# A change to a kernel

A Trainium2 kernel in raw Bass. Each change is traced through the code before it is run; then its result is given, and at the end why.

## The inputs

From the reference program:

~~~python
kernel_name = 'mk_gnn_ffn_d4_gnn_r8_0a086c'
~~~

The reference program's inputs, by name, type and shape:

~~~text
x: float32 [2500, 256]
src: int32 [42500]
dst: int32 [42500]
edge_attr_64: float32 [42500, 64]
L0_gnn_We: float32 [64, 256]
L0_gnn_be: float32 [256]
L0_gnn_W: float32 [256, 256]
L0_gnn_b: float32 [256]
L0_gnn_gamma: float32 [256]
L0_gnn_beta: float32 [256]
L0_ffn_Wr: float32 [256, 8]
L0_ffn_br: float32 [8]
L0_ffn_W1: float32 [8, 256, 256]
L0_ffn_b1: float32 [8, 256]
L0_ffn_g1: float32 [8, 256]
L0_ffn_be1: float32 [8, 256]
L0_ffn_m1: float32 [8, 256]
L0_ffn_v1: float32 [8, 256]
L0_ffn_W2: float32 [8, 256, 256]
L0_ffn_b2: float32 [8, 256]
L0_ffn_g2: float32 [8, 256]
L0_ffn_be2: float32 [8, 256]
L0_ffn_m2: float32 [8, 256]
L0_ffn_v2: float32 [8, 256]
L0_ffn_Wo: float32 [8, 256, 256]
L0_ffn_bo: float32 [8, 256]
L1_gnn_W: float32 [256, 256]
L1_ffn_router_w1: float32 [256, 128]
L1_ffn_router_b1: float32 [128]
L1_ffn_router_w2: float32 [128, 6]
L1_ffn_router_b2: float32 [6]
L1_ffn_expert_w1: float32 [6, 256, 256]
L1_ffn_expert_b1: float32 [6, 256]
L1_ffn_expert_w2: float32 [6, 256, 256]
L1_ffn_expert_b2: float32 [6, 256]
L1_ffn_expert_w3: float32 [6, 256, 256]
L1_ffn_expert_b3: float32 [6, 256]
L2_gnn_W1: float32 [256, 256]
L2_gnn_b1: float32 [256]
L2_gnn_W2: float32 [256, 256]
L2_gnn_att_src: float32 [256]
L2_gnn_att_dst: float32 [256]
L2_gnn_b2: float32 [256]
L2_ffn_W_gat: float32 [256, 16]
L2_ffn_att_src: float32 [4, 4]
L2_ffn_att_dst: float32 [4, 4]
L2_ffn_b_gat: float32 [16]
L2_ffn_ln_gamma: float32 [16]
L2_ffn_ln_beta: float32 [16]
L2_ffn_W1: float32 [4, 256, 512]
L2_ffn_b1: float32 [4, 512]
L2_ffn_W2: float32 [4, 512, 256]
L2_ffn_b2: float32 [4, 256]
L2_ffn_edge_index: int32 [2, 131072]
L3_gnn_W: float32 [256, 256]
L3_ffn_router_w: float32 [8, 256]
L3_ffn_w1: float32 [8, 256, 256]
L3_ffn_b1: float32 [8, 256]
L3_ffn_w2: float32 [8, 256, 256]
L3_ffn_b2: float32 [8, 256]
~~~

## The kernel

This version passes the check below. Parts that the changes do not touch are left out, as marked.

~~~python
from contextlib import ExitStack, contextmanager
import concourse.bass as bass
from concourse import mybir
F32 = mybir.dt.float32
I32 = mybir.dt.int32
ALU = mybir.AluOpType
ACT = mybir.ActivationFunctionType
AX = mybir.AxisListType.X
ds = bass.ds
N, D = 2500, 256
P, T = 125, 20
E1, K1 = 42500, 340
E2, K2, P2 = 131072, 1024, 128
ED = 64
CH = 500
NC = N // CH
HALF = N // 2
JH = T // 2
PAIRS = N * N
BIG = 1e30
# ... lines 21 to 26 left out
GR = 4
SUPER = 4
# ... lines 29 to 32 left out
def build(nc, a, out):
    ctx = ExitStack()
    with ctx:
        def sb(name, shape, dt=F32):
            return ctx.enter_context(nc.sbuf_tensor(name, shape, dt))
        def dram(name, shape, dt=F32):
            return nc.dram_tensor(name, shape, dt, kind="Internal").ap()
# ... lines 40 to 43 left out
        def sem(name):
            if name.startswith(ACROSS):
                if name not in sems:
                    sems[name] = ctx.enter_context(nc.semaphore(name))
                return sems[name]
            names = sems.setdefault(here[0], [])
            if name not in names:
                names.append(name)
            return local[names.index(name)]
        X = sb("X", [P, T, D])
        Y = sb("Y", [P, 5280])
        XT = sb("XT", [128, 2, N])
        ROWS = sb("ROWS", [128, 8, N])
        WORK = sb("WORK", [128, 10240])
        IDENT = sb("IDENT", [128, 128])
# ... lines 59 to 67 left out
        TMP = [sb(f"TMP{i}", [P, T, 8]) for i in range(3)]
# ... lines 69 to 75 left out
        COLS = sb("COLS", [128, 6, 16])
        BO = sb("BO", [8, D])
        PS = ctx.enter_context(nc.psum_tensor("PS", [128, 8, 512], F32))
# ... lines 79 to 83 left out
        pairs1 = dram("pairs1", [PAIRS + 128 * SUPER, 1])
        pairs2 = [dram(f"pairs2_{c}", [PAIRS + 128 * SUPER, 1]) for c in range(2)]
        SPARES = sb("SPARES", [128, SUPER])
        def rows_of(table):
            return table[0:PAIRS, :].rearrange("(t p n) o -> t p (n o)", p=P, n=N)
        def blocks_of(table):
            return table[0:PAIRS, :].rearrange("(t p q m) o -> q p t (m o)", p=P, q=T, m=P)
# ... lines 91 to 98 left out
        def hold(eng, name, value):
            eng.wait_ge(sem(name), value)
            if not isinstance(value, int):
                eng.sem_inc(sem(f"tick_{eng.engine.value}"), 1)
        class Steps:
            def __init__(self, eng, name):
                self.eng, self.name, self.base, self.k = eng, name, 0, 0
            def go(self, ins):
                ins.then_inc(sem(self.name), 1)
                self.k += 1
            def wait(self, but=0):
                hold(self.eng, self.name, self.base + (self.k - but))
            def step(self, ins):
                self.go(ins)
                self.wait()
            @contextmanager
            def loop(self, count, each):
                start = self.base + self.k
                with self.eng.Fori(0, count) as i:
                    self.base, self.k = i * each + start, 0
                    yield i
                    assert self.k == each, (self.k, each)
                self.base, self.k = start + count * each, 0
        def stage_end(eng):
            n = ends[eng.engine.value] = ends.get(eng.engine.value, 0) + 1
            here[0] = n
            eng.drain().then_inc(sem("stage_done"), 1)
            if eng.engine.value == "SP":
                eng.wait_ge(sem("stage_done"), 4 * n)
                eng.sem_clear(range(local[0].num, local[-1].num + 1)).then_inc(sem("stage_go"), 1)
            eng.wait_ge(sem("stage_go"), n)
            eng.drain()
        LOADED = 32
        LANES = (slice(0, 112), slice(112, P))
        def spread(sp, name, dst, src):
            for lanes in LANES:
                sp.dma_start(dst[lanes], src[lanes], allow_slow_non_contiguous=True).then_inc(sem(name), 16)
        class Loads:
            def __init__(self, sp, name):
                self.sp, self.name, self.n = sp, name, 0
            def spread(self, dst, src):
                spread(self.sp, self.name, dst, src)
                self.n += LOADED
            def __call__(self, dst, src):
                self.sp.dma_start(dst, src, allow_slow_non_contiguous=True).then_inc(sem(self.name), 16)
                self.n += 16
            def wait(self):
                self.sp.wait_ge(sem(self.name), self.n)
        def flat(t, a0, *shape):
            n = 1
            for s in shape:
                n *= s
            v = t[:, a0:a0 + n]
            if len(shape) == 2:
                v = v.rearrange("p (a b) -> p a b", b=shape[1])
            if len(shape) == 3:
                v = v.rearrange("p (a b c) -> p a b c", b=shape[1], c=shape[2])
            return v
# ... lines 157 to 159 left out
        T_W = flat(WORK, 9728, 2, 256)
        def turn_dve(dve, s, put, evac=None):
# ... lines 162 to 167 left out
            def round_out(i):
                for u in range(TU if evac else 0):
                    hold(dve, s + "_prod", i * TU + (u + TU + 1))
                    evac(i * TU + u, PS[0:P, TU + u, :]).then_inc(sem(s + "_out"), 1)
# ... lines 172 to 195 left out
        def turn_act(act, s, nb, bs, cols=0, keep=True, evac=None):
# ... lines 197 to 199 left out
            with act.Fori(0, T // TU) as i:
# ... lines 201 to 209 left out
                for u in range(TU if evac else 0):
                    hold(act, s + "_prod", i * TU + (u + TU + 1))
                    evac(i * TU + u, PS[0:P, TU + u, :]).then_inc(sem(s + "_out"), 1)
# ... lines 213 to 251 left out
        def setup_sp(sp):
            load = Loads(sp, "setup_loaded")
# ... lines 254 to 269 left out
            load.wait()
# ... lines 271 to 273 left out
            sp.wait_ge(sem("t0_stored"), LOADED)
# ... lines 275 to 330 left out
        def edges_sp(sp):
            sp.dma_start(WE[0:ED], a["L0_gnn_We"]).then_inc(sem("we_loaded"), 16)
            def group(g, u):
                hold(sp, "edge_prod", g * GR + GR)
                sp.dma_start(EA_T[0:ED, u, :], a["edge_t"][:, ds(g * (GR * P), GR * P)]
                             if not isinstance(g, int) else a["edge_t"][:, 0:GR * P]).then_inc(sem(f"ea_loaded{u}"), 16)
            group(0, 0)
            for table in (pairs1, *pairs2):
                sp.dma_start(table[PAIRS:PAIRS + 128 * SUPER, :].rearrange("(p a) o -> p (a o)", p=64),
                             ZERO[0:64, 0:2 * SUPER]).then_inc(sem("zeroed1" if table is pairs1 else "zeroed2"), 16)
# ... lines 341 to 374 left out
        def step_keys(u, j):
            if j < GR - 1:
                at = slice(SUPER * j, SUPER * (j + 1))
                return COL2[:, u, at], CODE2[:, u, at], BEFORE2, 128
            return COLG[:, u, GR:2 * GR], CODE_P[:, u * GR:(u + 1) * GR], BEFORE1, P
        def edges_pe(pe):
# ... lines 381 to 388 left out
            def group(g, u):
# ... lines 390 to 394 left out
                for j in range(GR):
# ... lines 396 to 404 left out
                    keys, _, _, n = step_keys(u, j)
# ... lines 406 to 414 left out
        def edges_act(act):
            act.sem_inc(sem("msg_ready"), 2)
            act.sem_inc(sem("sum_kept"), 2)
            def group(g, u):
                for j in range(GR):
                    k, b, s = g * GR + j, j % 2, u * GR + j
                    hold(act, "edge_added", k + 2 * GR + 1)
                    act.activation(MSG[0:P, b, 0:D], PS[0:P, 2 + b, 0:D], ACT.Relu).then_inc(sem("msg_ready"), 1)
                    hold(act, "edge_sums", k + 1)
                    hold(act, "rows_in", k + 1)
                    act.activation(SUMMED[0:P, s, :], PS[0:P, 4 + b, 0:AGG], ACT.Copy).then_inc(sem("sum_kept"), 1)
            for_groups(act, group)
            stage_end(act)
        def edges_dve(dve):
# ... lines 429 to 437 left out
            def group(g, u):
                at = ds(g * GR, GR) if not isinstance(g, int) else slice(0, GR)
# ... lines 440 to 497 left out
        SLOTS = 2 * SUPER
# ... lines 499 to 504 left out
        def stage_pairs(pool, u, which, rows, idx, cnt, at, n):
            pool.tensor_copy(SLOT_IDX[0:rows, u, which, 0:n], idx[:, some(at, n)]).then_inc(sem("staged"), 1)
            pool.tensor_copy(SLOT_CNT[0:rows, u, which, 0:n], cnt[:, some(at, n)]).then_inc(sem("staged"), 1)
# ... lines 508 to 511 left out
        def edges_pool(pool):
            pool.sem_inc(sem("rows_in"), 8)
            pool.wait_ge(sem("t0_stored"), LOADED)
            pool.wait_ge(sem("zeroed"), 2 * (LOADED + 16))
            def gather(g, u):
                at = ds(g * GR, GR) if not isinstance(g, int) else slice(g * GR, g * GR + GR)
                hold(pool, "edge_added", g * GR + GR)
                pool.tensor_copy(GIDX[:, u * GR:(u + 1) * GR], SRCI[:, at]).then_inc(sem("gidx"), 1)
# ... lines 520 to 566 left out
        def gin_sp(sp):
            load = Loads(sp, "gin_loaded")
# ... lines 569 to 575 left out
            load.wait()
            stage_end(sp)
        def gin_dve(dve):
# ... lines 579 to 600 left out
            dve.tensor_tensor(COLS[:, 5, 0:2], COLS[:, 2, 0:2], COLS[:, 4, 0:2], ALU.subtract).then_inc(sem("gin_bn"), 1)
            IN = flat(WORK, 0, 2, 2, P)
            dve.wait_ge(sem("gin_relu"), 2)
            with dve.Fori(0, T // 2) as i:
                for u in range(2):
                    hold(dve, "gin_back", i * 2 + (u + 1))
                    dve.tensor_copy(IN[:, u], XT[:, :, ds((i * 2 + u) * P, P)]).then_inc(sem("gin_cut"), 1)
                for u in range(2):
                    hold(dve, "gin_back", i * 2 + (u + 3))
                    dve.tensor_tensor(X[:, ds(i * 2 + u, 1), :], X[:, ds(i * 2 + u, 1), :],
                                      PS[0:P, u, 0:D].unsqueeze(1), ALU.add).then_inc(sem("gin_added"), 1)
# ... lines 612 to 636 left out
        def gin_act(act):
# ... lines 638 to 647 left out
            for m in range(2):
                act.activation(XT[:, m, :], O0[:, m, :], ACT.Relu, bias=COLS[:, 5, m:m + 1],
                               scale=COLS[:, 3, m:m + 1]).then_inc(sem("gin_relu"), 1)
            stage_end(act)
        def pairs_pool(pool):
# ... lines 653 to 655 left out
            def both(i, u):
                at = i * SLOTS
# ... lines 658 to 760 left out
        def experts_act(act, s, E, M1, three, func, scaled=False):
# ... lines 762 to 765 left out
            def nonlinear(dst, src, layer, e, m, M):
                bias = ECOL[:, 2 * layer, ds(e * M + m, 1)]
                scale = ECOL[:, 2 * layer + 1, ds(e * M + m, 1)] if scaled else 1.0
# ... lines 769 to 801 left out
        ECOL = sb("ECOL", [128, 4, 16])
        def gate_bias_sp(sp, s, E, bias):
            sp.dma_start(T_W[0:E, 0, :], a[bias]).then_inc(sem(s + "_bo"), 16)
# ... lines 805 to 826 left out
        def exp_act(act, s, tag, dst, src, scale=1.0):
            act.wait_ge(sem(s + tag + "_in"), 1)
            act.activation(dst, src, ACT.Exp, scale=scale).then_inc(sem(s + tag + "_out"), 1)
# ... lines 830 to 860 left out
        def norm_sp(sp, s, w, wshape, more=()):
            load = Loads(sp, s + "_loaded")
            if w:
                load(T_W[:, :, 0:wshape], w)
            for dst, src in more:
                load(dst, src)
            load.wait()
            stage_end(sp)
# ... lines 869 to 898 left out
        def evac_to(act, dst):
            return lambda t, ps: act.activation(dst[:, ds(t, 1), :], ps[:, 0:dst.shape[-1]].unsqueeze(1), ACT.Copy)
# ... lines 901 to 909 left out
        Y256 = Y[:, 0:T * D].rearrange("p (t d) -> p t d", d=D)
# ... lines 911 to 922 left out
        def zero_banks(pe, banks, done=None):
            for b in banks:
                ins = pe.matmul(PS[0:P, b, :], ZEROS[0:1, 0:P], ZEROS[0:1, :], start=done is None,
                                stop=done is not None, skip_group_check=True)
            if done:
                ins.then_inc(sem(done), 1)
        def sums_of(j):
            return PS[0:P, j // 2, (j % 2) * D:(j % 2 + 1) * D]
        def gcn_pe(pe, s):
            pe.sem_inc(sem(s + "_rows_used"), 2)
            for h in range(2):
# ... lines 934 to 936 left out
                with pe.Fori(0, T // 2) as i:
                    for u in range(2):
                        hold(pe, f"{s}_at{u}", i * LOADED + (h * T // 2 + 1) * LOADED)
                        for j in range(JH):
                            ins = pe.matmul(sums_of(j), AT[0][u][0:P, j * P:(j + 1) * P],
                                            Y256[:, ds(i * 2 + u, 1), :], start=False, stop=False,
                                            skip_group_check=True)
# ... lines 944 to 1014 left out
        def l1f_norm_act(act):
# ... lines 1016 to 1018 left out
            for c in range(NC):
# ... lines 1020 to 1023 left out
                act.activation(LG[:, 4 * c:4 * c + 4, 0:6],
                               PS[0:P, 4 + c % 2, 0:32].rearrange("p (j e) -> p j e", e=8)[:, :, 0:6],
                               ACT.Copy).then_inc(sem("l1f_logits"), 1)
# ... lines 1027 to 1084 left out
        def blocks_sp(sp, s, tables):
            with sp.Fori(0, T // 2) as i:
                for u in range(2):
                    hold(sp, s + "_turned", i * 2 + (u + 1))
                    for c, table in enumerate(tables):
                        spread(sp, f"{s}_blocks{u}", flat(WORK, (2 * c + u) * N, T, P),
                               blocks_of(table)[ds(i * 2 + u, 1)].rearrange("q p t m -> p (q t) m"))
            stage_end(sp)
        def turn_blocks(pe, s, i, u, n_tables):
            hold(pe, f"{s}_blocks{u}", i * (LOADED * n_tables) + LOADED * n_tables)
            hold(pe, s + "_mask", i * 2 + (u + 1))
            for b in range(T):
                ins = turn_block(pe, u, b, n_tables)
            ins.then_inc(sem(s + "_turned"), 1)
        def turn_block(pe, u, b, n_tables):
            for c in range(n_tables):
                ins = pe.matmul(PS[0:P, b // 4, (b % 4) * P:(b % 4 + 1) * P],
                                flat(WORK, (2 * c + u) * N, T, P)[0:P, b, :], IDENT[0:P, 0:P],
                                start=c == 0, stop=c == n_tables - 1)
            return ins
        def mask_act(act, s, i, u, mask):
            hold(act, s + "_turned", i * 2 + (u + 3))
            hold(act, s + "_max", i * 2 + (u + 1))
# ... lines 1108 to 1127 stand in the diff
                for u in range(2):
                    hold(dve, s + "_mask", i * 2 + (u + 2))
# ... lines 1130 to 1136 stand in the diff
        def shifts_dve(dve, s, heads):
            st = Steps(dve, s + "_steps")
            src, dst, mx, r1, r2, own, src02, tmp = (g[:, :, 0:heads] for g in GAT)
# ... lines 1140 to 1142 left out
            st.go(dve.tensor_tensor(r1, dst, mx, ALU.subtract))
            st.go(dve.scalar_tensor_tensor(r2, dst, 0.2, mx, ALU.mult, ALU.subtract))
# ... lines 1145 to 1147 left out
            st.step(dve.tensor_tensor(tmp, tmp, mx, ALU.subtract))
# ... lines 1149 to 1159 left out
        def att_act(act, s, heads, parts, stage_values=None):
# ... lines 1161 to 1176 left out
        def att_dve(dve, s, heads, parts, n_tables, prob, after):
            st = Steps(dve, s + "_steps")
            dve.sem_inc(sem(s + "_prob"), 2 * heads)
# ... lines 1180 to 1207 left out
        def att_pe(pe, s, heads, parts, prob, banks, product, after=None):
            pe.sem_inc(sem(s + "_used"), 2 * heads)
# ... lines 1210 to 1236 left out
        def acc(out_, lhsT, rhs, pe):
            return pe.matmul(out_, lhsT, rhs, start=False, stop=False, skip_group_check=True)
# ... lines 1239 to 1329 left out
        def scores_dve(dve):
# ... lines 1331 to 1333 left out
            spread = lambda v: v.unsqueeze(3).to_broadcast([P, T, 4, 4])
# ... lines 1335 to 1349 left out
            st.step(dve.reciprocal(C20[3][:], C20[2][:]))
# ... lines 1351 to 1353 left out
            st.step(dve.tensor_reduce(LG[:, :, 0:4], HT16.rearrange("p t (h e) -> p t e h", e=4), AX, ALU.add))
# ... lines 1355 to 1357 left out
        def scores_act(act):
            act.wait_ge(sem("l2s_in"), 1)
            act.activation(C20[2][:], C20[1][:], ACT.Sqrt).then_inc(sem("l2s_out"), 1)
            top2_act(act, "l2s")
# ... lines 1362 to 1537 stand in the diff
                act.activation(*max_row(n), ACT.Copy).then_inc(sem("l3r_kept0"), 1)
            stage_end(act)
        def l3_rows_dve(dve):
            for n in range(1, H * NC, 2):
# ... lines 1542 to 1645 stand in the diff
            st = stats_dve(dve, "l3f")
            turn_dve(dve, "l3f", put_norm(dve))
            st.step(dve.tensor_tensor(Y256, X[:], over_last(MEAN[:], D), ALU.subtract))
            st.step(dve.tensor_tensor(Y256, Y256, over_last(RSTD[:], D), ALU.mult))
            st.step(dve.tensor_tensor(X[:], X[:], Y256, ALU.add))
# ... lines 1651 to 1654 left out
        def l3f_norm_act(act):
            stats_act(act, "l3f")
            turn_act(act, "l3f", 2, 128, 8, evac=evac_to(act, LG[:]))
            exp_act(act, "l3f", "_sm", TMP[1][:], TMP[0][:])
            stage_end(act)
        def idle(*engines):
            for eng in engines:
                stage_end(eng)
        w256 = lambda name: a[name].rearrange("(k p) n -> p k n", p=128)
        block = ctx.enter_context(nc.Block())
        @block.sync
        def _(sp):
# ... lines 1667 to 1673 left out
            norm_sp(sp, "l1n", w256("L1_gnn_W"), D)
            sp.wait_ge(sem("pairs_added"), 16 * K1)
            table_sp(sp, "l1g", [pairs1])
            l1f_norm_sp(sp)
            experts_sp(sp, "l1e", 6, 2, ("L1_ffn_expert_w1", "L1_ffn_expert_w2", "L1_ffn_expert_w3"))
            gate_bias_sp(sp, "l1e", 6, "L1_ffn_expert_b3")
            norm_sp(sp, "l2n", w256("L2_gnn_W1"), D, [(ROW[:, 0, :], bcast(a["L2_gnn_b1"], P))])
            table_sp(sp, "l2a", [pairs1])
# ... lines 1682 to 1688 stand in the diff
            l2f_norm_sp(sp)
            idle(sp)
            for c in range(2):
                sp.wait_ge(sem(f"pairs2_added{c}"), 16 * K2 // 2)
            blocks_sp(sp, "l2h", pairs2)
            idle(sp)
            idle(sp)
            att_sp(sp, "l2j", 4, HALVES, pairs2)
            idle(sp)
# ... lines 1698 to 1707 left out
            sp.wait_ge(sem("stored"), LOADED)
        @block.gpsimd
        def _(pool):
# ... lines 1711 to 1715 left out
        def _(act):
# ... lines 1717 to 1725 left out
            idle(act)
            l1f_norm_act(act)
            experts_act(act, "l1e", 6, 2, True, ACT.Relu)
            gate_bias_act(act, "l1e", 6)
            gcn_norm_act(act, "l2n")
# ... lines 1731 to 1743 stand in the diff
            scores_act(act)
# ... lines 1745 to 1751 stand in the diff
            experts_act(act, "l3e", 8, 2, False, ACT.Gelu)
            gate_bias_act(act, "l3e", 8)
        @block.vector
        def _(dve):
# ... lines 1756 to 1765 left out
            experts_dve(dve, "l1e", 6)
            gate_bias_dve(dve, "l1e", 6)
            gcn_norm_dve(dve, "l2n", 1, 2)
# ... lines 1769 to 1781 stand in the diff
            scores_dve(dve)
            experts_dve(dve, "l2e", 4)
# ... lines 1784 to 1792 left out
        def _(pe):
# ... lines 1794 to 1837 left out
    before = np.arange(128)
# ... lines 1839 to 1854 left out
~~~

## The check

Each version is built for the chip and then run in the instruction-level simulator with its race detector on. The run must end, and the outputs must be finite and agree with the reference within bounds. A version can fail by a data race, a semaphore race, a deadlock, NaN or inf, wrong values, a read of memory that it has not written, or a refusal by the build. The simulator fills memory that was never written with NaN and refuses most reads of bytes that still belong to an earlier tile. The race detector takes semaphore waits and drains, with what follows from them, as order. Queue order serves between TensorE's matmuls and transposes, except in the row-tile case below; on another engine it does not order a compute instruction's write after an earlier compute instruction's read, whatever the distance. It also counts as data races, when nothing orders them, two engines on one PSUM bank and 32-partition quadrant, reads included; two matmuls from different row tiles of one tiling mode into one bank and quadrant; and two Pool instructions in which different Q7 cores both read or both write the same 16 partitions, the cores being counted from each operand's start partition. A wait on an engine's compute instruction covers its earlier compute instructions. Most reads of SBUF or PSUM bytes last written under another tensor's name are refused, padding included.

## Change 1, to the kernel above

~~~diff
--- before.py
+++ after.py
@@ -1108,20 +1108,49 @@
             act.activation(mask, PS[0:P, 0:5, 0:CH], ACT.Relu, bias=CONST[0:P, 0:1],
                            scale=-BIG).then_inc(sem(s + "_mask"), 1)
         MASK = [ROWS[0:P, r, :].rearrange("p (c n) -> p c n", n=CH) for r in (4, 6)]
-        MXS = sb("MXS", [P, 40])
+        MXS = sb("MXS", [P, 80])
+        MASK_B = [ROWS[0:P, r, 0:N // 2].bitcast(mybir.dt.bfloat16).rearrange("p (c n) -> p c n", n=CH) for r in (4, 6)]
+        mask_t = dram("mask_t", [T, P, N], mybir.dt.bfloat16)
+        def l2m_sp(sp):
+            def keep(n, i, u):
+                hold(sp, "l2m_mask", n + 2)
+                spread(sp, f"l2m_kept{u}", MASK_B[u].rearrange("p c n -> p (c n)"),
+                       mask_t[ds(n, 1)].rearrange("t p n -> p (t n)") if not isinstance(n, int) else mask_t[n])
+            def load(n, u):
+                hold(sp, "l2m_turned", n + 1)
+                spread(sp, f"l2m_blocks{u}", flat(WORK, u * N, T, P),
+                       blocks_of(pairs1)[ds(n, 1) if not isinstance(n, int) else slice(n, n + 1)]
+                       .rearrange("q p t m -> p (q t) m"))
+            load(0, 0)
+            with sp.Fori(0, T // 2 - 1) as i:
+                load(i * 2 + 1, 1)
+                keep(i * 2, i, 0)
+                load(i * 2 + 2, 0)
+                keep(i * 2 + 1, i, 1)
+            load(T - 1, 1)
+            keep(T - 2, 0, 0)
+            keep(T - 1, 0, 1)
+            for u in range(2):
+                sp.wait_ge(sem(f"l2m_kept{u}"), LOADED * (T // 2 + 1))
+            stage_end(sp)
         def nbmax_pe(pe, s, n_tables):
             pe.sem_inc(sem(s + "_turned"), 2)
             with pe.Fori(0, T // 2) as i:
                 for u in range(2):
                     turn_blocks(pe, s, i, u, n_tables)
             stage_end(pe)
-        def nbmax_act(act, s):
+        def nbmax_act(act, s, masks):
             act.sem_inc(sem(s + "_mask"), 1)
+            if s == "l2m":
+                for u in range(2):
+                    act.sem_inc(sem(f"l2m_kept{u}"), LOADED)
             with act.Fori(0, T // 2) as i:
                 for u in range(2):
-                    mask_act(act, s, i, u, MASK[u])
+                    if s == "l2m":
+                        hold(act, f"l2m_kept{u}", i * LOADED + LOADED)
+                    mask_act(act, s, i, u, masks[u])
             stage_end(act)
-        def nbmax_dve(dve, s, heads):
+        def nbmax_dve(dve, s, heads, masks):
             st = Steps(dve, s + "_steps")
             dve.sem_inc(sem(s + "_max"), 2)
             with st.loop(T // 2, 2 * heads) as i:
@@ -1130,7 +1159,7 @@
                     hold(dve, s + "_max", i * 2 + (u + 2))
                     for h in range(heads):
                         st.step(dve.tensor_tensor_reduce(ROWS[0:P, 5, :], ROWS[0:P, h, :],
-                                                         MASK[u].rearrange("p c n -> p (c n)"), 1.0, -BIG, ALU.subtract, ALU.max, MXS[:, h:h + 1]))
+                                                         masks[u].rearrange("p c n -> p (c n)"), 1.0, -BIG, ALU.subtract, ALU.max, MXS[:, h:h + 1]))
                     dve.tensor_copy(GAT[2][:, ds(i * 2 + u, 1), 0:heads], MXS[:, 0:heads].unsqueeze(1)
                                     ).then_inc(sem(s + "_max"), 1)
             stage_end(dve)
@@ -1362,176 +1391,119 @@
             stage_end(act)
         H, DH = 8, 32
         BF16 = mybir.dt.bfloat16
-        HI, MID, LO = 0, 1, 2
-        SOURCE_PARTS = ((HI, MID, HI), (MID, LO, HI))
-        TARGET_PARTS = ((HI, HI, MID), (MID, HI, LO))
-        MOVES = [sum(v.count(q) for v in TARGET_PARTS) + 4 * sum(v.count(q) for v in SOURCE_PARTS)
-                 for q in (HI, MID, LO)]
-        KR = 3 * DH
-        VW = DH + 1
-        V33 = Y[:, 0:T * H * VW].rearrange("p (t h e) -> p t h e", h=H, e=VW)
-        TARGET = [ROWS[:, 4 * m:4 * m + 4, :].rearrange("p a b -> p (a b)").bitcast(BF16)
-                  .rearrange("p (h n) -> p h n", h=H) for m in range(2)]
-        PART = flat(WORK, 2048, 6000).bitcast(BF16).rearrange("p (q h n) -> p q h n", q=3, h=H)[0:DH]
-        SOURCE = [flat(WORK, 7500 + 1000 * u, 1000).bitcast(BF16).rearrange("p (m h n) -> p m h n", m=2, h=H)
-                  for u in range(2)]
-        MASK3 = (flat(WORK, 5000, NC, CH)[0:P], XT[0:P, 0, :].rearrange("p (c n) -> p c n", n=CH))
+        G4 = H // 2
+        HT = ROWS[:, 0:2, :]
+        NEG_ROW = ROWS[:, 2, :].bitcast(BF16).rearrange("p (m n) -> p m n", m=2)
+        ONES_B, NIDENT_B, IDENT_B = (ROWS[:, 3, 64 * q:64 * q + 64].bitcast(BF16) for q in range(3))
+        ONES_32 = ROWS[0:P, 3, 192:192 + DH]
+        MASK_IN = [flat(WORK, u * (N // 2), N // 2).bitcast(BF16) for u in range(4)]
         MX3 = G
-        source_tiles = dram("source_tiles", [T, KR, 2, H * P], BF16)
-        NEGS = sb("NEGS", [P, KR + T * H * 3], BF16)
-        NEG = [NEGS[:, KR:].rearrange("p (t h q) -> p t h q", h=H, q=3)[:, :, :, q] for q in range(3)]
-        IDENT_B = flat(WORK, 0, 64)[0:P].bitcast(BF16)
+        NEGS = sb("NEGS", [P, 96 + T * H * 3], BF16)
+        NEG = [NEGS[:, 96:].rearrange("p (t h q) -> p t h q", h=H, q=3)[:, :, :, q] for q in range(3)]
+        def group(g, n=DH):
+            return slice(DH * g, DH * g + n)
         def l3_norm_sp(sp):
-            load = Loads(sp, "l3g_loaded")
-            load(T_W, w256("L3_gnn_Wt"))
-            for q in (HI, MID, LO):
-                sp.sem_inc(sem(f"l3g_moved{q}"), 16 * MOVES[q])
-            with sp.Fori(0, NC) as c:
-                for q in (HI, MID, LO):
-                    hold(sp, "l3g_part", c * 6 + (2 * q + 8))
-                    for m in range(2):
-                        for b in range(3):
-                            rows = slice(DH * b, DH * b + DH)
-                            if TARGET_PARTS[m][b] == q:
-                                sp.dma_start(TARGET[m][rows, :, ds(c * CH, CH)], PART[:, q, :, :]
-                                             ).then_inc(sem(f"l3g_moved{q}"), 16)
-                            for j in range(4 if SOURCE_PARTS[m][b] == q else 0):
-                                sp.dma_start(source_tiles[ds(c * 4 + j, 1), rows, m, :].rearrange("t r n -> r (t n)")
-                                             .rearrange("r (h n) -> r h n", h=H), PART[:, q, :, j * P:(j + 1) * P]
-                                             ).then_inc(sem(f"l3g_moved{q}"), 16)
-            for q in (HI, MID, LO):
-                sp.wait_ge(sem(f"l3g_moved{q}"), 16 * MOVES[q] * (NC + 1))
-            stage_end(sp)
+            norm_sp(sp, "l3g", w256("L3_gnn_Wt"), D)
         def l3_norm_dve(dve):
             dve.wait_ge(sem("l3g_loaded"), 16)
             st = stats_dve(dve, "l3g")
-            st.step(dve.memset(V33[:, :, :, DH:VW], 1.0))
+            st.go(dve.memset(ONES_B, 1.0))
+            st.go(dve.memset(ONES_32, 1.0))
+            st.go(dve.memset(NEGS[:, 0:96], 0.0))
+            st.go(dve.tensor_copy(IDENT_B, IDENT[:]))
+            st.step(dve.tensor_scalar(NIDENT_B, IDENT[:], -1.0, None, ALU.mult))
             turn_dve(dve, "l3g", put_norm(dve))
-            with dve.Fori(0, NC) as c:
-                for q in (HI, MID):
-                    for g in range(2):
-                        hold(dve, "l3g_part", c * 6 + (2 * q + g + 7))
-                        dve.tensor_tensor(PS[0:DH, 4 * g:4 * g + 4, 0:CH], PS[0:DH, 4 * g:4 * g + 4, 0:CH],
-                                          PART[:, q, 4 * g:4 * g + 4, :], ALU.subtract).then_inc(sem("l3g_rest"), 1)
             stage_end(dve)
         def l3_norm_pe(pe):
             pe.wait_ge(sem("l3g_loaded"), 16)
             turn_pe(pe, "l3g", 2, 128, D)
             pe.wait_ge(sem("l3g_out"), TU + T)
-            with pe.Fori(0, NC) as c:
-                for h in range(H):
-                    if h % 4 == 0:
-                        hold(pe, "l3g_part", c * 6 + (5 + h // 4))
-                    for k in range(2):
-                        ins = pe.matmul(PS[0:DH, h, 0:CH], T_W[:, k, h * DH:(h + 1) * DH],
-                                        XT[:, k, ds(c * CH, CH)], start=k == 0, stop=k == 1)
-                    if h % 4 == 3:
-                        ins.then_inc(sem("l3g_hp"), 1)
+            for n in range(2 * NC):
+                m, c = n // NC, n % NC
+                if n >= 8:
+                    pe.wait_ge(sem("l3g_h"), n - 7)
+                for k in range(2):
+                    ins = pe.matmul(PS[:, n % 8, 0:CH], T_W[:, k, m * 128:(m + 1) * 128],
+                                    XT[:, k, c * CH:(c + 1) * CH], start=k == 0, stop=k == 1)
+                ins.then_inc(sem("l3g_hp"), 1)
             stage_end(pe)
         def l3_norm_act(act):
             stats_act(act, "l3g")
-            turn_act(act, "l3g", 2, 128, D,
-                     evac=lambda t, ps: act.activation(V33[:, ds(t, 1), :, 0:DH].rearrange("p t h e -> p (t h) e"),
-                                                       ps[:, 0:D].rearrange("p (h e) -> p h e", e=DH), ACT.Copy))
-            act.sem_inc(sem("l3g_part"), 6)
-            with act.Fori(0, NC) as c:
-                for q in (HI, MID, LO):
-                    hold(act, f"l3g_moved{q}", c * (16 * MOVES[q]) + 16 * MOVES[q])
-                    for g in range(2):
-                        if q == HI:
-                            hold(act, "l3g_hp", c * 2 + (g + 1))
-                        else:
-                            hold(act, "l3g_rest", c * 4 + (2 * q + g - 1))
-                        act.activation(PART[:, q, 4 * g:4 * g + 4, :], PS[0:DH, 4 * g:4 * g + 4, 0:CH], ACT.Copy
-                                       ).then_inc(sem("l3g_part"), 1)
+            turn_act(act, "l3g", 2, 128, D, evac=evac_to(act, Y256))
+            for n in range(2 * NC):
+                act.wait_ge(sem("l3g_hp"), n + 1)
+                act.activation(HT[:, n // NC, n % NC * CH:(n % NC + 1) * CH], PS[:, n % 8, 0:CH], ACT.Copy
+                               ).then_inc(sem("l3g_h"), 1)
             stage_end(act)
-        def source_load(sp, s, t, u):
-            sp.dma_start(SOURCE[u][0:KR].rearrange("p m h n -> p (m h n)"),
-                         source_tiles[ds(t, 1)].rearrange("t r m n -> r (t m n)")).then_inc(sem(f"{s}_source{u}"), 16)
+        def scores3(pe, m, t, c, banks, last):
+            for g in range(G4):
+                ins = pe.matmul(PS[0:P, banks[g], 0:CH], HT[group(g), m, t * P:(t + 1) * P],
+                                HT[group(g), m, c * CH:(c + 1) * CH], start=True, stop=last)
+            return ins
         def l3_max_sp(sp):
-            with sp.Fori(0, T // 2) as i:
-                for u in range(2):
-                    hold(sp, "l3m_turned", i * 2 + (u + 1))
-                    spread(sp, f"l3m_blocks{u}", flat(WORK, u * N, T, P),
-                           blocks_of(pairs1)[ds(i * 2 + u, 1)].rearrange("q p t m -> p (q t) m"))
-                    hold(sp, "l3m_max", i * 2 + (u + 1))
-                    source_load(sp, "l3m", i * 2 + u, u)
+            for t in range(T):
+                if t >= 4:
+                    sp.wait_ge(sem("l3m_s"), 2 * NC * (t - 3))
+                spread(sp, f"l3m_mask{t % 4}", MASK_IN[t % 4], mask_t[t])
             stage_end(sp)
         def l3_max_pe(pe):
-            pe.sem_inc(sem("l3m_turned"), 2)
-            turn_blocks(pe, "l3m", 0, 0, 1)
-            def tile(i, u, last=False):
-                hold(pe, f"l3m_source{u}", i * 16 + 16)
-                for r in range(H * NC):
-                    if r == 0 and not last:
-                        hold(pe, f"l3m_blocks{1 - u}", (i + u) * LOADED + LOADED)
-                        hold(pe, "l3m_mask", i * 2 + (u + 2))
-                    if r < T and not last:
-                        turned = turn_block(pe, 1 - u, r, 1)
-                        if r == T - 1:
-                            turned.then_inc(sem("l3m_turned"), 1)
-                    h, c = r // NC, r % NC
-                    hold(pe, "l3m_read", i * (2 * H * NC) + (u * H * NC + r + (1 if r else 3)))
-                    for m in range(2):
-                        ins = pe.matmul(PS[0:P, 5 + r % 3, 0:CH], SOURCE[u][0:KR, m, h, :],
-                                        TARGET[m][0:KR, h, c * CH:(c + 1) * CH], start=m == 0, stop=m == 1)
-                    ins.then_inc(sem("l3m_s"), 1)
-            with pe.Fori(0, T // 2 - 1) as i:
-                tile(i, 0)
-                tile(i, 1)
-            tile(T // 2 - 1, 0)
-            tile(T // 2 - 1, 1, last=True)
+            for n in range(T * 2 * NC):
+                t, m, c = n // (2 * NC), n // NC % 2, n % NC
+                banks = [G4 * (n % 2) + g for g in range(G4)]
+                if n >= 2:
+                    pe.wait_ge(sem("l3m_read"), n - 1)
+                scores3(pe, m, t, c, banks, False)
+                if m == 0 and c == 0:
+                    pe.wait_ge(sem(f"l3m_mask{t % 4}"), LOADED * (t // 4 + 1))
+                for g in range(G4):
+                    ins = pe.matmul(PS[0:P, banks[g], 0:CH], NIDENT_B[0:P, 0:P],
+                                    MASK_IN[t % 4][0:P, c * CH:(c + 1) * CH], start=False, stop=True)
+                ins.then_inc(sem("l3m_s"), 1)
             stage_end(pe)
-        def l3_max_act(act):
-            act.sem_inc(sem("l3m_mask"), 1)
-            with act.Fori(0, T // 2) as i:
-                for u in range(2):
-                    mask_act(act, "l3m", i, u, MASK3[u])
-            stage_end(act)
         def l3_max_dve(dve):
-            dve.sem_inc(sem("l3m_max"), 2)
-            dve.sem_inc(sem("l3m_read"), 3)
-            with dve.Fori(0, T // 2) as i:
-                for u in range(2):
-                    hold(dve, "l3m_mask", i * 2 + (u + 2))
-                    hold(dve, "l3m_max", i * 2 + (u + 2))
-                    for r in range(H * NC):
-                        g = i * (2 * H * NC) + (u * H * NC + r)
-                        hold(dve, "l3m_s", g + 1)
-                        dve.tensor_tensor_reduce(PS[0:P, 5 + r % 3, 0:CH], PS[0:P, 5 + r % 3, 0:CH],
-                                                 MASK3[u][:, r % NC, :], 1.0, -BIG, ALU.subtract, ALU.max,
-                                                 MXS[:, r:r + 1]).then_inc(sem("l3m_read"), 1)
-                    hold(dve, "l3m_read", i * (2 * H * NC) + ((u + 1) * H * NC + 3))
-                    dve.tensor_reduce(MX3[:, ds(i * 2 + u, 1), :].rearrange("p t h -> p (t h)"),
-                                      MXS[:].rearrange("p (h c) -> p h c", c=NC), AX, ALU.max
-                                      ).then_inc(sem("l3m_max"), 1)
+            def tile_max(t):
+                dve.wait_ge(sem("l3m_read"), 2 * NC * (t + 1))
+                for m in range(2):
+                    at = H * NC * (t % 2) + m * G4 * NC
+                    ins = dve.tensor_reduce(MX3[:, t, m * G4:m * G4 + G4], MXS[:, at:at + G4 * NC]
+                                            .rearrange("p (c g) -> p g c", g=G4), AX, ALU.max)
+                ins.then_inc(sem("l3m_max"), 1)
+            for n in range(T * 2 * NC):
+                t, m, c = n // (2 * NC), n // NC % 2, n % NC
+                dve.wait_ge(sem("l3m_s"), n + 1)
+                if m == 0 and c == 0 and t >= 2:
+                    dve.wait_ge(sem("l3m_max"), t - 1)
+                b, at = G4 * (n % 2), H * NC * (t % 2) + (m * NC + c) * G4
+                dve.tensor_reduce(MXS[:, at:at + G4], PS[0:P, b:b + G4, 0:CH], AX, ALU.max
+                                  ).then_inc(sem("l3m_read"), 1)
+                if m == 0 and c == 0 and t:
+                    tile_max(t - 1)
+            tile_max(T - 1)
             st = Steps(dve, "l3m_steps")
-            dve.wait_ge(sem("l3m_max"), 2 + T)
+            dve.wait_ge(sem("l3m_max"), T)
             st.step(dve.tensor_scalar(TMP[0][:], MX3[:], -BIG / 2, -1.0, ALU.is_gt, ALU.mult))
             st.step(dve.tensor_tensor(TMP[1][:], MX3[:], TMP[0][:], ALU.mult))
             for q in range(3):
                 st.step(dve.tensor_copy(NEG[q], TMP[1][:]))
                 if q < 2:
                     st.step(dve.tensor_tensor(TMP[1][:], TMP[1][:], NEG[q], ALU.subtract))
-            for u in range(2):
-                st.go(dve.memset(SOURCE[u][KR:KR + 3, :, :, :], 1.0))
-            st.go(dve.memset(NEGS[:, 0:KR], 0.0))
-            st.go(dve.tensor_copy(IDENT_B, IDENT[0:P, :]))
-            st.step(dve.memset(VPAD, 0.0))
             stage_end(dve)
         def l3_rows_pe(pe):
             for n in range(H * NC):
                 h, c = n // NC, n % NC
+                skip = DH * (h % G4)
                 if n >= 8:
                     pe.wait_ge(sem(f"l3r_kept{n % 2}"), (n - 8) // 2 + 1)
                 for j in range(4):
-                    at = ((c * 4 + j) * H + h) * 3
-                    ins = pe.matmul(PS[0:KR + 3, n % 8, j * P:(j + 1) * P], NEGS[:, at:at + KR + 3], IDENT_B[:, 0:P],
-                                    start=True, stop=True)
+                    at = 96 + ((c * 4 + j) * H + h) * 3
+                    ins = pe.matmul(PS[0:skip + 3, n % 8, j * P:(j + 1) * P], NEGS[:, at - skip:at + 3],
+                                    IDENT_B[0:P, 0:P], start=True, stop=True)
                 ins.then_inc(sem("l3r_spread"), 1)
             stage_end(pe)
         def max_row(n):
-            return (TARGET[0][KR:KR + 3, n // NC, n % NC * CH:(n % NC + 1) * CH], PS[KR:KR + 3, n % 8, 0:CH])
+            h, c = n // NC, n % NC
+            rows = group(h % G4, 3)
+            return NEG_ROW[rows, h // G4, c * CH:(c + 1) * CH], PS[rows, n % 8, 0:CH]
         def l3_rows_act(act):
             for n in range(0, H * NC, 2):
                 act.wait_ge(sem("l3r_spread"), n + 1)
@@ -1542,104 +1514,97 @@
                 dve.wait_ge(sem("l3r_spread"), n + 1)
                 dve.tensor_copy(*max_row(n)).then_inc(sem("l3r_kept1"), 1)
             stage_end(dve)
-        GH = 3
-        VPAD = flat(WORK, 5000, 2 * H, GH * VW)[0:P]
-        A3 = [flat(WORK, u * CH, CH)[0:P] for u in range(2)]
-        E3 = [flat(WORK, 1000 + r * CH, CH)[0:P] for r in range(4)]
-        P3 = [flat(WORK, 3000 + r * CH, CH)[0:P] for r in range(4)]
-        SUMS3 = XT[0:GH * VW, 0, 0:3 * CH].rearrange("p (g n) -> p g n", g=3)
-        O3 = XT[0:P, 1, 0:4 * H * DH].rearrange("p (j e) -> p j e", e=DH)
+        E3 = [flat(WORK, q * 2 * CH, 2, CH)[0:P] for q in range(8)]
+        A3 = [flat(WORK, 8000 + u * CH, CH) for u in range(4)]
+        R3, O3 = XT[:, 0, 0:CH], XT[:, 0, CH:2 * CH]
+        SUM_BANK, ONE_BANK = 6, 7
+        def unit(n):
+            k, t = n // T, n % T
+            return k // NC, k % NC, t
+        def pair_banks(q):
+            return 2 * (q % 3)
         def l3_att_sp(sp):
-            with sp.Fori(0, NC) as c:
-                with sp.Fori(0, T // 2) as i:
-                    for u in range(2):
-                        n = c * T + i * 2 + u
-                        hold(sp, "l3a_prob", n * H + H)
-                        spread(sp, f"l3a_at{u}", A3[u], rows_of(pairs1)[ds(i * 2 + u, 1), :, ds(c * CH, CH)]
-                               .rearrange("t p n -> p (t n)"))
-                        source_load(sp, "l3a", i * 2 + u, u)
+            for n in range(2 * NC * T):
+                m, c, t = unit(n)
+                if n >= 4:
+                    sp.wait_ge(sem("l3a_prob"), 2 * (n - 3))
+                spread(sp, f"l3a_at{n % 4}", A3[n % 4],
+                       rows_of(pairs1)[t:t + 1, :, c * CH:(c + 1) * CH].rearrange("t p n -> p (t n)"))
             stage_end(sp)
         def l3_att_pe(pe):
-            pe.sem_inc(sem("l3a_used"), 2 * H)
-            with pe.Fori(0, NC) as c:
-                hold(pe, "l3a_taken", c + 1)
-                zero_banks(pe, range(3))
-                with pe.Fori(0, T // 4) as i:
-                    def scores(u, h):
-                        n = c * T + i * 4 + u
-                        if h == 0:
-                            hold(pe, f"l3a_source{u % 2}", c * (16 * T // 2) + i * 32 + (16 * (u // 2) + 16))
-                        hold(pe, "l3a_exp", n * H + (h + 1))
-                        for m in range(2):
-                            rows = slice(0, KR + 3 if m == 0 else KR)
-                            ins = pe.matmul(PS[0:P, 3 + h % 4, 0:CH], SOURCE[u % 2][rows, m, h, :],
-                                            TARGET[m][rows, h, ds(c * CH, CH)], start=m == 0, stop=m == 1)
-                        ins.then_inc(sem("l3a_s"), 1)
-                    def values(u, h):
-                        n = c * T + i * 4 + u
-                        if h == 0:
-                            hold(pe, "l3a_pad", n + 1)
-                        hold(pe, "l3a_prob", n * H + (h + 1 + 2 * H))
-                        acc(PS[0:GH * VW, h // GH, 0:CH], VPAD[:, (u % 2) * H + h, :], P3[h % 4], pe
-                            ).then_inc(sem("l3a_used"), 1)
-                    for k in range(4 * H + 3):
-                        if k < 4 * H:
-                            scores(k // H, k % H)
-                        if k >= 3:
-                            values((k - 3) // H, (k - 3) % H)
-                zero_banks(pe, range(3), "l3a_chunk")
-                hold(pe, "l3a_sums", c + 1)
+            def scores(n):
+                m, c, t = unit(n)
+                if n:
+                    pe.wait_ge(sem("l3a_exp"), 2 * n - 1)
+                banks = [pair_banks(2 * n + g // 2) + g % 2 for g in range(G4)]
+                scores3(pe, m, t, c, banks, False)
+                for g in range(G4):
+                    ins = pe.matmul(PS[0:P, banks[g], 0:CH], ONES_B[group(g, 3), 0:P],
+                                    NEG_ROW[group(g, 3), m, c * CH:(c + 1) * CH], start=False, stop=True)
+                ins.then_inc(sem("l3a_s"), 1)
+            def values(n):
+                m, c, t = unit(n)
+                pe.wait_ge(sem("l3a_prob"), 2 * n + 2)
+                for bank in (SUM_BANK, ONE_BANK):
+                    for g in range(G4):
+                        lhsT = Y256[:, t, m * 128 + DH * g:m * 128 + DH * g + DH] if bank == SUM_BANK else ONES_32
+                        ins = pe.matmul(PS[group(g), bank, 0:CH], lhsT, E3[(2 * n + g // 2) % 8][:, g % 2, :],
+                                        start=t == 0, stop=t == T - 1, skip_group_check=True)
+                ins.then_inc(sem("l3a_used"), 1)
+            def back(k):
+                pe.wait_ge(sem("l3a_o"), k + 1)
                 for j in range(4):
-                    for g in range(3):
-                        ins = pe.transpose(PS[0:P, j, g * GH * VW:(g + 1) * GH * VW],
-                                           SUMS3[:, g, j * P:(j + 1) * P], IDENT[0:GH * VW, 0:GH * VW])
+                    ins = pe.transpose(PS[0:P, ONE_BANK, j * 128:(j + 1) * 128], O3[:, j * P:(j + 1) * P], IDENT[:])
                 ins.then_inc(sem("l3a_back"), 1)
+            units = 2 * NC * T
+            for n in range(units):
+                scores(n)
+                if n >= T and n % T == 2:
+                    back(n // T - 1)
+                    pe.wait_ge(sem("l3a_taken"), n // T)
+                if n >= 2:
+                    values(n - 2)
+            values(units - 2)
+            values(units - 1)
+            back(2 * NC - 1)
             stage_end(pe)
         def l3_att_act(act):
-            act.sem_inc(sem("l3a_exp"), 4)
-            with act.Fori(0, NC) as c:
-                with act.Fori(0, T // 2) as i:
-                    for u in range(2):
-                        n = c * T + i * 2 + u
-                        hold(act, "l3a_used", n * H + H)
-                        for r in range(GH):
-                            heads = slice(u * H + r, (u + 1) * H, GH)
-                            ins = act.activation(VPAD[:, heads, r * VW:(r + 1) * VW],
-                                                 V33[:, ds(i * 2 + u, 1), r:H:GH, :].rearrange("p t h e -> p (t h) e"),
-                                                 ACT.Copy)
-                        ins.then_inc(sem("l3a_pad"), 1)
-                        for h in range(H):
-                            hold(act, "l3a_s", n * H + (h + 1))
-                            hold(act, "l3a_prob", n * H + (h + 13))
-                            act.activation(E3[h % 4], PS[0:P, 3 + h % 4, 0:CH], ACT.Exp, scale=float(DH) ** -0.5
-                                           ).then_inc(sem("l3a_exp"), 1)
-                hold(act, "l3a_chunk", c + 1)
-                act.activation(SUMS3, PS[0:GH * VW, 0:3, 0:CH], ACT.Copy).then_inc(sem("l3a_sums"), 1)
+            for n in range(2 * NC * T):
+                act.wait_ge(sem("l3a_s"), n + 1)
+                if n >= 4:
+                    act.wait_ge(sem("l3a_used"), n - 3)
+                for q in (2 * n, 2 * n + 1):
+                    b = pair_banks(q)
+                    act.activation(E3[q % 8], PS[0:P, b:b + 2, 0:CH], ACT.Exp, scale=float(DH) ** -0.5
+                                   ).then_inc(sem("l3a_exp"), 1)
             stage_end(act)
         def l3_att_dve(dve):
-            dve.sem_inc(sem("l3a_prob"), 2 * H)
-            dve.sem_inc(sem("l3a_taken"), 1)
             st = Steps(dve, "l3a_steps")
-            with st.loop(NC, 4) as c:
-                with dve.Fori(0, T // 2) as i:
-                    for u in range(2):
-                        n = c * T + i * 2 + u
-                        hold(dve, f"l3a_at{u}", c * (LOADED * T // 2) + i * LOADED + LOADED)
-                        for h in range(H):
-                            hold(dve, "l3a_exp", n * H + (h + 5))
-                            hold(dve, "l3a_used", n * H + (h + 2 * H - 3))
-                            dve.scalar_tensor_tensor(P3[h % 4], E3[h % 4], 1.0, A3[u], ALU.min, ALU.mult
-                                                     ).then_inc(sem("l3a_prob"), 1)
-                hold(dve, "l3a_back", c + 1)
-                ps = PS[0:P, 0:4, 0:H * VW].rearrange("p j (h e) -> p j h e", e=VW)
-                st.step(dve.tensor_scalar(TMP[0][:, 0:4, :], ps[:, :, :, DH], 1e-30, None, ALU.max))
-                st.step(dve.reciprocal(TMP[0][:, 4:8, :], TMP[0][:, 0:4, :]))
-                O3v = O3.rearrange("p (j h) e -> p j h e", h=H)
-                st.step(dve.tensor_tensor(O3v, ps[:, :, :, 0:DH],
-                                          TMP[0][:, 4:8, :].unsqueeze(3).to_broadcast([P, 4, H, DH]), ALU.mult))
-                dve.sem_inc(sem("l3a_taken"), 1)
-                st.step(dve.tensor_tensor(X[:, ds(c * 4, 4), :], X[:, ds(c * 4, 4), :],
-                                          O3.rearrange("p (j h) e -> p j (h e)", h=H), ALU.add))
+            def divide(k):
+                dve.wait_ge(sem("l3a_used"), T * (k + 1))
+                st.step(dve.tensor_scalar(R3, PS[:, ONE_BANK, 0:CH], 1e-30, None, ALU.max))
+                st.step(dve.reciprocal(R3, R3))
+                dve.tensor_tensor(O3, PS[:, SUM_BANK, 0:CH], R3, ALU.mult).then_inc(sem("l3a_o"), 1)
+            def add(k):
+                m, c, _ = unit(k * T)
+                dve.wait_ge(sem("l3a_back"), k + 1)
+                x = X[:, 4 * c:4 * c + 4, m * 128:(m + 1) * 128]
+                dve.tensor_tensor(x, x, PS[0:P, ONE_BANK, :].rearrange("p (j e) -> p j e", e=128), ALU.add
+                                  ).then_inc(sem("l3a_taken"), 1)
+            for n in range(2 * NC * T):
+                k, t = n // T, n % T
+                dve.wait_ge(sem(f"l3a_at{n % 4}"), LOADED * (n // 4 + 1))
+                for q in (2 * n, 2 * n + 1):
+                    dve.wait_ge(sem("l3a_exp"), q + 1)
+                    dve.scalar_tensor_tensor(E3[q % 8], E3[q % 8], 1.0,
+                                             A3[n % 4][0:P].unsqueeze(1).to_broadcast([P, 2, CH]), ALU.min, ALU.mult
+                                             ).then_inc(sem("l3a_prob"), 1)
+                if k and t == 1:
+                    divide(k - 1)
+                if k and t == 2:
+                    add(k - 1)
+            divide(2 * NC - 1)
+            add(2 * NC - 1)
             stage_end(dve)
         def l3f_norm_dve(dve):
             dve.wait_ge(sem("l3f_loaded"), 16 * 2)
@@ -1682,7 +1647,7 @@
             norm_sp(sp, "l2b", w256("L2_gnn_W2"), D, [(ROW[:, 0, :], bcast(a["L2_gnn_att_src"], P)),
                                                       (ROW[:, 1, :], bcast(a["L2_gnn_att_dst"], P))])
             idle(sp)
-            blocks_sp(sp, "l2m", [pairs1])
+            l2m_sp(sp)
             idle(sp)
             norm_sp(sp, "l2q", None, 0, [(ROW[:, 1, :], bcast(a["L2_gnn_b2"], P))])
             att_sp(sp, "l2c", 1, THIRDS, [pairs1])
@@ -1731,13 +1696,13 @@
             idle(act)
             l2b_act(act)
             rows_act(act, "l2r", columns(0, 1, 0))
-            nbmax_act(act, "l2m")
+            nbmax_act(act, "l2m", MASK_B)
             shifts_act(act, "l2q", 1)
             rows_act(act, "l2q", shift_rows(1))
             att_act(act, "l2c", 1, THIRDS)
             l2f_norm_act(act)
             rows_act(act, "l2g", columns(0, 4, 0))
-            nbmax_act(act, "l2h")
+            nbmax_act(act, "l2h", MASK)
             shifts_act(act, "l2i", 4)
             rows_act(act, "l2i", shift_rows(4))
             att_act(act, "l2j", 4, HALVES, l2j_values(act))
@@ -1745,7 +1710,7 @@
             experts_act(act, "l2e", 4, 4, False, ACT.Gelu)
             gate_bias_act(act, "l2e", 4)
             l3_norm_act(act)
-            l3_max_act(act)
+            idle(act)
             l3_rows_act(act)
             l3_att_act(act)
             l3f_norm_act(act)
@@ -1769,13 +1734,13 @@
             l2a_dve(dve)
             l2b_dve(dve)
             idle(dve)
-            nbmax_dve(dve, "l2m", 1)
+            nbmax_dve(dve, "l2m", 1, MASK_B)
             shifts_dve(dve, "l2q", 1)
             idle(dve)
             att_dve(dve, "l2c", 1, THIRDS, 1, PROB1, l2c_after(dve))
             l2f_norm_dve(dve)
             idle(dve)
-            nbmax_dve(dve, "l2h", 4)
+            nbmax_dve(dve, "l2h", 4, MASK)
             shifts_dve(dve, "l2i", 4)
             idle(dve)
             att_dve(dve, "l2j", 4, HALVES, 2, PROB4, l2f_after(dve))
~~~

### Trace

1. The diff, in order.
 - `MXS` grows to 80 columns. `MASK_B` is a bf16 view of `ROWS` rows 4 and 6. `mask_t` is a new internal DRAM tensor [20, 125, 2500] bf16.
 - `l2m_sp` replaces `blocks_sp` for l2m, with `load` and `keep` and semaphores `l2m_kept0/1`.
 - `nbmax_act` and `nbmax_dve` take `masks`; for l2m, ACT also holds on `l2m_kept{u}`.
 - l3 setup: `HT` in `ROWS` rows 0 to 1, `NEG_ROW` in row 2, constants in row 3, `MASK_IN` in `WORK`.
 - The l3 norm, max, rows and attention stages are rewritten, max and attention with row tiles of 32. `l3_max_act` becomes `idle(act)`.
 - The call sites pass `MASK_B` to l2m and `MASK` to l2h.

2. Counts in `l2m_sp`. `load(n)` holds `l2m_turned` at n+1. PE seeds it with 2, so load(2) needs 3, meaning block 0 is turned. Loads run 0, then 1 to 18 in nine trips, then 19; keeps run 0 to 17, then 18 and 19. `keep(0)` holds `l2m_mask` at 2: the seed of 1 plus the first mask. ACT seeds `l2m_kept{u}` with 32 and holds i*32+32, so mask 2 waits for both DMAs of keep(0). The end wait is 32*11 = 32 + 10*32. PE waits for mask n-1 only, so no cycle forms, and each threshold has one set of increments that meets it.

3. Which way does `keep` move data? The helper is `def spread(sp, name, dst, src)`, with body `sp.dma_start(dst[lanes], src[lanes], ...)`. `load` passes `flat(WORK, u * N, T, P)` third and the DRAM view fourth, which is a load. `keep` passes `MASK_B[u].rearrange("p c n -> p (c n)")` third and `mask_t[ds(n, 1)]...` fourth. So `MASK_B[u]` is the destination and `mask_t` the source. The DMA brings `mask_t[0]` into `ROWS` row 4 (row 6 for u = 1) rather than storing the mask.

4. Does anything write `mask_t` before that? Its uses are its declaration, the two forms in `keep`, and `spread(sp, f"l3m_mask{t % 4}", MASK_IN[t % 4], mask_t[t])` in `l3_max_sp`, which is also a source. It is declared in this change, so no unchanged line can name it. No write exists. The first trip of `keep`, with n = 0, u = 0, reads 112 rows and then 13 rows of 2500 bf16 elements that were never written, and the simulator holds NaN there. All 20 keeps and all 20 mask loads of l3m do the same.

5. What else does the reversed copy meet? Once `l2m_mask` reaches 2, DVE also starts `tensor_tensor_reduce` on `masks[0]`, after its hold on `l2m_mask` at i*2+(u+2) (the line just before the hunk). SP's DMA into the same bytes holds the same value. Neither waits for the other: `keep` does not wait on `l2m_max`, and DVE does not wait on `l2m_kept`. So DVE's read of `ROWS[0:P, 4, 0:1250]` and the DMA's write are unordered, which is also a data race. With the intended direction both would be reads and the holds would suffice.

6. Which comes first? Both follow from the same DMA. DVE can start as soon as the mask count arrives, while the Trainium skill's DMA page gives roughly 2 µs of fixed cost, mostly completion, for a transfer. The DMA must fetch its source before it can write its destination, so the unwritten read precedes the conflicting write within the instruction. If the unwritten read were merely carried as NaN, the race would be reported instead, with NaN in `GAT[2]` behind it.

7. Remaining places: l3 norm. For n = 8, bank 0 is reused after `l3g_h` reaches 1, the copy of n = 0; n = 9 needs 2. `HT` row 32g+e of plane m is channel m*128+32g+e, head 4m+g. The constants in row 3 occupy words 0 to 63, 64 to 127, 128 to 191 and 192 to 223, disjoint and written before use. The bodies of `stats_dve` and `put_norm` are left out.

8. l3 max. n = 0 uses banks 0 to 3, n = 1 banks 4 to 7, and n = 2 returns to 0 to 3 after `l3m_read` is 1. Bank g only sees row tile g and the full-height mask matmul, which is another tiling mode. `MXS` half t%2 is rewritten at t = 2 after `l3m_max` is 1, which is `tile_max(0)`. The final wait of 200 equals 20*10. `MASK_IN` slot 0 is refilled at t = 4 after `l3m_s` is 10. The ordering holds; only the contents of `mask_t` are wrong.

9. l3 rows. For h = 3, skip is 96 and `at` is at least 96, so `at - skip` starts at 0 inside the zeroed columns. The output is 99 rows and rows 96 to 98 are copied. ACT takes even banks and DVE odd ones, so they never share a bank.

10. l3 attention. n = 0 fills banks 0 to 3, n = 1 banks 4, 5, 0, 1 after one exp, and n = 2 banks 2 to 5 after three. `E3` has eight slots, four units, freed by `l3a_used` at n-3. `A3[3]` spans 9500 to 9999 over `T_W`, whose earlier load belongs to the norm stage. At n = 22 PE runs `scores`, then `back(0)` after `l3a_o`, then waits `l3a_taken` 1 before restarting banks 6 and 7. DVE divides at unit 21, after `l3a_used` 20 from values(19), issued at PE step 21, and adds at unit 22. `R3` is rewritten only after `l3a_back`, which follows the last read of it through `l3a_o`. That chain closes, also for `back(9)`.

11. Weighing. The reversed arguments in `keep` are certain on every schedule. The forecast is failure in the l2m stage, first as a read of never-written `mask_t`. The second possibility is the race on `MASK_B` between DVE's read and the DMA's write, and after that NaN. No fault was found in the l3 rewrite itself.

Verdict before the run: it reads memory that it has not written, or goes out of bounds (chance of passing: 3 in 100).

### Result

The version produced NaN or inf.

~~~text
NonfiniteError: mask_t has 280000 nan elements, 100%
~~~

## Trying a fix

Steps 3 and 4 found this fault. The 280000 NaN elements of `mask_t` are the first part of `keep(0)`, 112 lanes of 2500 elements, read as source. The repair must make `mask_t` the destination and `MASK_B[u]` the source, for dynamic and static tiles alike.

~~~diff
--- before.py
+++ after.py
@@ -1115,6 +1115,7 @@
             def keep(n, i, u):
                 hold(sp, "l2m_mask", n + 2)
-                spread(sp, f"l2m_kept{u}", MASK_B[u].rearrange("p c n -> p (c n)"),
-                       mask_t[ds(n, 1)].rearrange("t p n -> p (t n)") if not isinstance(n, int) else mask_t[n])
+                spread(sp, f"l2m_kept{u}",
+                       mask_t[ds(n, 1)].rearrange("t p n -> p (t n)") if not isinstance(n, int) else mask_t[n],
+                       MASK_B[u].rearrange("p c n -> p (c n)"))
             def load(n, u):
                 hold(sp, "l2m_turned", n + 1)
~~~

Each mask is now stored after ACT wrote it and before ACT reuses its slot, and the end wait lands all 20 tiles before the l3 loads. DVE and the DMA both only read `MASK_B`, so the race of step 5 goes too. The counts are unchanged. The risk is the rewritten l3 code, which had not yet run: row tiles mixed with full-height matmuls, column tiles in banks 6 and 7, or a left-out helper. Its printed waits close, so passing is likely. Chance of passing: 84 in 100.

The patched version passed the check.

The run confirms the swap and, in the simulator, the rewritten l3 stages together; the patched version was not run on a chip. The patch cures the fault: `mask_t` gets the masks that `l3_max_sp` loads. It adds no wait and gives up no part of the change, and both forms of the tile index are mended in the one call. The other printed calls of `spread` have loads in the right order.

## Why change 1 failed

The signature `spread(sp, name, dst, src)` in the code decides the case: the third argument is written and the fourth is read. Before the change, l2m used `blocks_sp`, whose `spread` is a load, and l3m turned `pairs1` again for its masks, so no mask passed through DRAM. With the swap, the `l2m_kept` holds keep ACT from rewriting a buffer that is still being stored.

A chip would be harmed too, though not run: by the code, each mask buffer would be overwritten with whatever the DRAM held, and l3m would use it as its mask.

The trace in hindsight. Steps 3 and 4 decided it. The result came as a nonfinite source, not as a refused read.

Step 6's alternative, "If the unwritten read were merely carried as NaN, the race would be reported instead", is not borne out: the NaN was reported on `mask_t` itself.

Step 9 is false where it says "`at - skip` starts at 0 inside the zeroed columns". For h = 3, `at` starts at 96 + 9 = 105, so the slice starts at 9, and its 99 columns run past column 95, the last zeroed one. The rows so affected that lie below row 96 are not copied.

Step 5's race is absent from the patched version, where DVE and the DMA both read `MASK_B`. That pass also supports steps 7, 8 and 10 in the simulator, and the rows copied in step 9. Step 7 left `stats_dve` and `put_norm` open as left out.

To carry over. When a change adds a DRAM buffer moved by a copy helper, match each call against the helper's destination and source order, and find, for each part of the buffer that is read, a write that is ordered before the read.
